# A change to a kernel

A Trainium2 kernel in raw Bass. Each change is traced through the code before it is run; then its result is given, and at the end why.

## The inputs

From the reference program:

~~~python
kernel_name = 'mk_metaformer_d2_conv_nchw128_r2_36a2cf'
~~~

The reference program's inputs, by name, type and shape:

~~~text
x: float32 [4, 64, 128, 128]
L0_conv_s_ll: float32 [64]
L0_conv_s_lh: float32 [64]
L0_conv_s_hl: float32 [64]
L0_conv_s_hh: float32 [64]
L0_conv_w1: float32 [64, 256]
L0_conv_b1: float32 [64]
L0_conv_w2: float32 [256, 64]
L0_conv_b2: float32 [256]
L0_ffn_gate_w: float32 [32, 64]
L0_ffn_gate_b: float32 [32]
L0_ffn_weight1: float32 [32, 65, 256]
L0_ffn_weight2: float32 [32, 257, 64]
L1_conv_w_ud: float32 [64, 64, 9]
L1_conv_w_du: float32 [64, 64, 9]
L1_conv_w_lr: float32 [64, 64, 9]
L1_conv_w_rl: float32 [64, 64, 9]
L1_ffn_router_w: float32 [64, 8]
L1_ffn_router_b: float32 [8]
L1_ffn_expert_w: float32 [8, 64, 64]
L1_ffn_expert_b: float32 [8, 64]
~~~

## The kernel

This version passes the check below. Parts that the changes do not touch are left out, as marked.

~~~python
import numpy as np
import concourse.bass as bass
from concourse import mybir
from contextlib import ExitStack
F32 = mybir.dt.float32
F32R = mybir.dt.float32r
BF16 = mybir.dt.bfloat16
U32 = mybir.dt.uint32
ACT = mybir.ActivationFunctionType
ALU = mybir.AluOpType
AXX = mybir.AxisListType.X
P = 128
B, C, H, W = 4, 64, 128, 128
# ... lines 14 to 21 left out
E1 = 8
# ... lines 23 to 31 left out
def wait(engine, sem, count):
    if not isinstance(count, int) or count > 0:
        engine.wait_ge(sem, count)
def settle(engine, sem):
    engine.sem_inc(sem, 1)
def pipelined(engine, step, total, unroll, lag, tail=0, head=1):
# ... lines 38 to 41 left out
            step(k, u)
    for t in range(total - tail * unroll, total + lag):
        step(t // unroll, t % unroll)
LN_EXP_SET = 6
def load_ln_exp(nc, act):
    act.add_instruction(mybir.InstLoadActFuncSet(
        act_func_set_id=LN_EXP_SET, name=nc.get_next_instruction_name(), engine=mybir.EngineType.Activation, ins=[], outs=[]))
class Chain:
    def __init__(self, engine, sem, base=0, count=0):
        self.engine, self.sem, self.base, self.count = engine, sem, base, count
    def __call__(self, instruction):
        self.count += 1
        instruction.then_inc(self.sem, 1)
        self.engine.wait_ge(self.sem, self.base + self.count)
def bcast(ap, axis, count):
    out = ap.unsqueeze(axis)
    shape = list(out.shape)
    shape[axis] = count
    return out.to_broadcast(shape)
class Mem:
    def __init__(self, nc, ctx, phase):
        self.nc, self.ctx, self.phase = nc, ctx, phase
    def sb(self, name, shape, dt=F32):
        return self.ctx.enter_context(self.nc.sbuf_tensor(f"{self.phase}_{name}", shape, dt))
    def ps(self, name, shape=(P, 512), dt=F32):
        return self.ctx.enter_context(self.nc.psum_tensor(f"{self.phase}_{name}", list(shape), dt))
    def sem(self, name):
# ... lines 69 to 74 stand in the diff
    def take(self, *shape, parts=P):
        n = int(np.prod(shape))
        v = self.tensor[0:parts, self.at:self.at + n]
        self.at += n
        assert self.at <= self.tensor.shape[1]
        if len(shape) == 1:
            return v
        names = "abcde"[:len(shape)]
        sizes = {c: s for c, s in zip(names, shape)}
        return v.rearrange(f"p ({' '.join(names)}) -> p {' '.join(names)}", **sizes)
def setup_block0(nc, g, a):
    with ExitStack() as ctx:
        m = Mem(nc, ctx, "su")
        w1n = m.sb("w1n", [C, 4, 2, C])
        w2n = m.sb("w2n", [P, 4, C + 1])
        s4 = m.sb("s4", [P, 4])
        gwn = m.sb("gwn", [E0, 2, C])
        es = m.sb("es", [P, 4])
        sg = m.sb("sg", [P, 1])
        tmp = m.sb("tmp", [P, 4, C + 1])
        bcomb = m.sb("bcomb", [P, 2, C + 1])
        gtb = m.sb("gtb", [P, 2 * E0])
        psT = m.ps("psT")
        psG = m.ps("psG")
        psB = m.ps("psB")
        loaded, ident_ready, const_ready = m.sem("loaded"), m.sem("ident"), m.sem("const")
        turned, gate_blocks, gate_centred = m.sem("turned"), m.sem("gblk"), m.sem("gcen")
        rec_ready, rec_turned, exp_ready, chain, done = (
            m.sem("rec"), m.sem("recT"), m.sem("es"), m.sem("chain"), m.sem("done"))
        NL = 2 * 8 + 1 + 4 + 1
        with nc.Block() as block:
            @block.sync
            def _(sp):
                def load(dst, src):
                    sp.dma_start(dst, src, allow_slow_non_contiguous=True).then_inc(loaded, 16)
                for h in range(2):
                    part = slice(h * C, h * C + C)
                    load(w1n[:, :, h], a["w1"].rearrange("o (j c) -> o j c", j=4))
                    load(gwn[:, h], a["gate_w"])
                    load(w2n[part, :, 0:C], a["w2"].rearrange("(j c) o -> c j o", j=4))
                    load(w2n[part, :, C:C + 1], a["b2"].rearrange("(j c o) -> c j o", j=4, o=1))
                    for j, s in enumerate(("s_ll", "s_lh", "s_hl", "s_hh")):
                        load(s4[part, j:j + 1], a[s].rearrange("(c o) -> c o", o=1))
                load(g.b1[:], a["b1"].rearrange("(c o) -> c o", o=1))
# ... lines 119 to 129 stand in the diff
                pool.memset(g.ident, 0.0).then_inc(ident_ready, 1)
                pool.wait_ge(ident_ready, 1)
                pool.affine_select(out=g.ident, in_=g.ident, compare_op=ALU.not_equal, fill=1.0,
                                   base=0, pattern=[[-1, P]], channel_multiplier=1).then_inc(ident_ready, 1)
            @block.vector
            def _(dve):
                link = Chain(dve, chain)
                link(dve.memset(g.J[:], 0.0))
                dve.memset(g.J[0:C, 0:C], 1.0 / C)
                dve.memset(g.J[C:P, C:P], 1.0 / C)
                dve.memset(g.eps[:, 0:1], EPS_C)
                dve.memset(g.eps[:, 1:2], EPS_T)
                dve.memset(gtb[:], 0.0)
                for low in g.lowS:
                    dve.memset(low[C:C + 1], 1.0)
                dve.memset(g.E[:, TOK:TOK + PAD], SENTINEL)
                dve.memset(sg[0:C], 1.0)
                link(dve.memset(sg[C:P], -1.0))
                dve.wait_ge(ident_ready, 2)
                dve.tensor_tensor(g.Cm[:], g.ident, g.J[:], ALU.subtract).then_inc(const_ready, 1)
                dve.wait_ge(loaded, 16 * NL)
                dve.scalar_tensor_tensor(tmp[:, 0], w2n[:, 1], sg[:], w2n[:, 0], ALU.mult, ALU.add)
                link(dve.scalar_tensor_tensor(tmp[:, 1], w2n[:, 3], sg[:], w2n[:, 2], ALU.mult, ALU.add))
                dve.tensor_tensor(tmp[:, 2], tmp[:, 0], tmp[:, 1], ALU.add)
                link(dve.tensor_tensor(tmp[:, 3], tmp[:, 0], tmp[:, 1], ALU.subtract))
                dve.tensor_scalar(bcomb[:], tmp[:, 2:4], 0.5, None, ALU.mult).then_inc(rec_ready, 1)
                dve.wait_ge(turned, 1)
# ... lines 157 to 196 left out
def wavelet_mixer(nc, g, a):
# ... lines 198 to 201 left out
    with ExitStack() as ctx:
# ... lines 203 to 206 left out
        s = {n: m.sem(n) for n in (
# ... lines 208 to 210 left out
        Jr, Cmr, exact_ready = m.sb("Jr", [P, P], F32R), m.sb("Cmr", [P, P], F32R), m.sem("exact")
# ... lines 212 to 214 left out
        with nc.Block() as block:
            @block.sync
            def _(sp):
                def load(k, u):
                    wait(sp, x1_out[u], k * 16)
                    settle(sp, g.settled)
                    wait(sp, s["logits"], k * U + u - U + 1)
                    wait(sp, s["tturned"], k * U + u - U + 1)
                    rows = k * (JR * U // B) + (u // B) * JR
                    for t in range(2):
                        sp.dma_start(xr[u][t * C:t * C + C].rearrange("p (j w) -> p j w", j=JR),
                                     x_src[u % B, t][:, bass.ds(rows, JR), :]).then_inc(xin[u], 16)
                def step(k, u):
                    kk, uu = back(k, u, -AHEAD, U)
                    if valid(kk, uu, U, CHUNKS):
                        load(kk, uu)
                    k3, u3 = back(k, u, S_REC, U)
                    if valid(k3, u3, U, CHUNKS):
                        wait(sp, s["x1"], k3 * U + u3 + 1)
                        sp.dma_start(g.x1s[bass.ds(k3 * U + u3, 1)].rearrange("t p n -> p (t n)"),
                                     xr[u3]).then_inc(x1_out[u3], 16)
                    k4, u4 = back(k, u, S_TOK, U)
                    if valid(k4, u4, U, CHUNKS):
                        wait(sp, s["tcopied"], k4 * U + u4 + 1)
                        rows = k4 * (JR * U // B) + (u4 // B) * JR
                        sp.dma_start(tok_dst[u4 % B][:, bass.ds(rows, JR), :],
                                     ts[u4 % 4].rearrange("p (j x) -> p j x", j=JR)
# ... lines 242 to 247 stand in the diff
                for u in range(4):
                    sp.wait_ge(tok_out[u], 16 * (CHUNKS // 4))
            @block.tensor
            def _(pe):
                pe.wait_ge(exact_ready, 1)
                def step(k, u):
                    c3, u3 = back(k, u, S_REC, U)
                    if valid(c3, u3, U, CHUNKS):
                        n = c3 * U + u3
                        wait(pe, s["low_s"], n + 1)
                        wait(pe, s["x1"], n)
                        for v in range(2):
                            last = pe.matmul(rec[:, v * (N // 2):(v + 1) * (N // 2)], g.Brec[0:C + 1, v],
                                             lowS[u3 % 2], start=True, stop=True)
                        last.then_inc(s["rec"], 1)
                    c5, u5 = back(k, u, S_TVAR, U)
                    if valid(c5, u5, U, CHUNKS) and u5 % 2 == 1:
                        pair = c5 * (U // 2) + u5 // 2
                        wait(pe, s["tsquared"], 2 * pair + 2)
                        wait(pe, s["tln"], pair)
                        for half in range(2):
                            last = pe.matmul(tv[half * C:half * C + C, :], g.J[:, C - E0:C + E0],
                                             tsq[half], start=True, stop=True)
                        last.then_inc(s["tvar"], 2)
                        wait(pe, s["glog"], pair)
                        for half in range(2):
                            last = pe.matmul(lg[half * C:half * C + C, :], g.Gc, xr[u5 - 1 + half],
# ... lines 275 to 422 left out
def expert_choice(nc, g, a):
    with ExitStack() as ctx:
# ... lines 425 to 444 left out
        chain, swap_ready, swapped, biased, exped, packed, swapped2, rows_ready, gathered = (
            m.sem(n) for n in ("chain", "swr", "sw", "nb", "exp", "pk", "sw2", "rows", "gath"))
        indexed, vln, vexp, pooled_r, poolT, pT_r, hid_r, hT_r, out_r, oT_r, outT_r, done = (
            m.sem(n) for n in ("mi", "vln", "vexp", "pool", "poolT", "pT", "hid", "hT", "out", "oT", "outT", "dn"))
# ... lines 449 to 451 left out
        with nc.Block() as block:
            @block.vector
            def _(dve):
                link = Chain(dve, chain)
# ... lines 456 to 496 left out
                mine = [own[:, :, i * K0:i * K0 + K0].unsqueeze(3).to_broadcast(shape) for i in range(2)]
                them = [oth[:, :, i * K0:i * K0 + K0].unsqueeze(2).to_broadcast(shape) for i in range(2)]
# ... lines 499 to 530 left out
                src = psp[0:C, 256:256 + E0 * B].rearrange("p (e a b) -> p a b e", e=E0, a=2)
                for h in range(2):
                    last = dve.tensor_copy(oT[0:C, :, :, h], src)
# ... lines 534 to 571 left out
            def _(pe):
# ... lines 573 to 583 left out
                pe.wait_ge(g.experts_loaded, 16 * 3)
                pooled_of = pT[0:C + 1].rearrange("p (b e) -> p e b", b=B)
                for e in range(E0):
                    for t in range(2):
                        at = (t * E0 + e) * B
                        last = pe.matmul(psh[:, at:at + B], g.W1[0:C + 1, e, t * P:t * P + P],
# ... lines 590 to 595 left out
                for e in range(E0):
                    for t in range(2):
                        last = pe.matmul(out[:, e * B:e * B + B], g.W2[:, e, t, :], hT[:, t, e * B:e * B + B],
# ... lines 599 to 605 left out
def apply_and_first_scan(nc, g, a):
# ... lines 607 to 609 left out
    with ExitStack() as ctx:
# ... lines 611 to 616 left out
        s = {n: m.sem(n) for n in ("delta", "x2", "centred", "squared", "var", "lnv", "rstd", "normed")}
# ... lines 618 to 642 left out
        with nc.Block() as block:
            @block.sync
            def _(sp):
                def load(k, b, buf):
                    wait(sp, x2_out[b], k * 16)
                    settle(sp, g.settled)
                    wait(sp, s["centred"], k * B + b - B + 1)
                    sp.dma_start(buf[b], g.x1s[bass.ds(k * B + b, 1)].rearrange("t p n -> p (t n)")
                                 ).then_inc(xin[b], 16)
                def body(k, buf, following):
                    for b in range(B):
                        if exists(k):
                            if b < 2:
                                load(k, b + 2, buf)
                            elif exists(k + 1):
                                load(k + 1, b - 2, following)
# ... lines 659 to 661 left out
                for sem in g.weight_sems:
                    sp.sem_clear(sem)
                for b in range(2):
                    load(0, b, early)
# ... lines 666 to 669 left out
            def _(pe):
# ... lines 671 to 686 left out
                def centre(k, b, buf):
                    wait(pe, s["x2"], k * B + b + 1)
                    wait(pe, s["normed"], k * B + b + 1 - B)
                    src = buf[b].rearrange("p (q v) -> p v q", v=2)
                    for h in range(2):
                        for v in range(2):
                            last = pe.matmul(xc[b][v * C:v * C + C, h * (N // 2):(h + 1) * (N // 2)],
                                             g.Cm[:, h * C:h * C + C], src[:, v], start=True, stop=True)
# ... lines 695 to 729 left out
            def _(dve):
# ... lines 731 to 750 left out
                def norm(k, b, n):
                    kk, bb = back(k, b, 1, B)
                    wait(dve, s["rstd"], n + 1)
                    at = bb * HP * WP + kk * (JR * WP)
                    dve.tensor_tensor(Xv[:, :, bass.ds(at, JR * WP)],
                                      xc[bb][:].rearrange("p (s n) -> p s n", s=2),
                                      sq[bb % 2][:].rearrange("p (s n) -> p s n", s=2), ALU.mult
# ... lines 758 to 770 left out
def scan_weights(nc, g, a, passes, in_x):
    with ExitStack() as ctx:
        m = Mem(nc, ctx, f"sw{passes[0]}")
        v = Views(g.X, 0)
        wn = {i: v.take(2, C * TAPS, parts=C) if in_x else m.sb(f"wn{i}", [C, 2, C * TAPS]) for i in passes}
        wf = [v.take(TAPS, C) if in_x else m.sb(f"wf{i}", [P, TAPS, C]) for i in range(2)]
        ident = v.take(P) if in_x else m.sb("id", [P, P])
        loads = 16 * 2 * len(passes)
        psa, psb = ([m.ps(f"{n}{i}") for i in range(2)] for n in ("a", "b"))
        loaded, idr, turned, copied, chain, done, pads = g.weight_sems
# ... lines 781 to 787 left out
        with nc.Block() as block:
            @block.sync
            def _(sp):
                for i in passes:
                    w = ("w_ud", "w_du", "w_lr", "w_rl")[i]
                    for h in range(2):
                        sp.dma_start(wn[i][:, h], a[w].rearrange("o c t -> o (c t)")).then_inc(loaded, 16)
                sp.wait_ge(loaded, loads)
            @block.tensor
            def _(pe):
                pe.wait_ge(loaded, loads)
                pe.wait_ge(idr, 1)
                for n, i in enumerate(passes):
                    wait(pe, copied, n - 1)
                    wv = wn[i][:].rearrange("o h (c t) -> o t (h c)", t=TAPS)
                    for t in range(TAPS):
                        dst = psa[n % 2][:, t * C:t * C + C] if t < A8 else psb[n % 2][:, 0:C]
                        last = pe.transpose(dst, wv[:, t], ident[0:C, 0:C])
                    last.then_inc(turned, 1)
            @block.scalar
            def _(act):
                for n in range(len(passes)):
                    act.wait_ge(turned, n + 1)
                    wait(act, done, n - 1)
                    act.activation(wf[n % 2][:, 0:A8], psa[n % 2][:].rearrange("p (t c) -> p t c", t=A8), ACT.Copy)
                    act.activation(wf[n % 2][:, A8], psb[n % 2][:, 0:C], ACT.Copy).then_inc(copied, 1)
            @block.vector
# ... lines 815 to 820 stand in the diff
                    for t in (g.Thi[i], g.Tlo[i]):
                        Tv = t[:].rearrange("p (d po c) -> p d po c", d=ND, po=2)
                        dve.memset(Tv[0:C, 0, 1, :].bitcast(F32), 0.0)
                        dve.memset(Tv[C:P, ND - 1, 0, :].bitcast(F32), 0.0)
                    dve.wait_ge(copied, n + 1)
                    for pi in range(2):
                        for dst, t0, taps in blocks(g.Thi[i][:], pi):
                            last = dve.tensor_copy(dst, wf[n % 2][pi * C:pi * C + C, t0:t0 + 2 * taps - 1:2, :])
                    link(last)
                    for pi in range(2):
                        his = blocks(g.Thi[i][:], pi)
                        for (dst, t0, taps), (hi, _, _) in zip(blocks(g.Tlo[i][:], pi), his):
# ... lines 833 to 841 stand in the diff
        ps = [m.ps(f"ps{r}") for r in range(2)]
        hi_ready, full_ready, lo_ready, conv_done, turned = g.scan_sems[i % 2]
        Xv = g.X[:].rearrange("p (s b j w) -> p s b j w", s=2, b=B, j=HP)
        def line(j, slot):
            if vertical:
                return Xv[:, slot, :, bass.ds(j, 1), :].rearrange("p b j w -> p b (j w)")
            return Xv[:, slot, :, :, bass.ds(j, 1)].rearrange("p b j w -> p b (j w)")
        def place(k, r):
            return (63 - k, 1 - r) if reverse else (k, r)
        inner = slice(2, 2 + 64)
        with nc.Block() as block:
            if i in (1, 2):
                @block.sync
# ... lines 855 to 860 stand in the diff
                    n = 2 * k + r
                    out = ps[r][:, 0:B * 64].rearrange("p (b w) -> p b w", b=B)
                    pe.wait_ge(hi_ready, n)
                    for t in (g.Tlo[i], g.Thi[i]):
                        for d in range(ND):
                            pe.matmul(out, t[:, d * P:d * P + P], g.yh[:, :, d:d + 64],
                                      start=(t is g.Tlo[i] and d == 0), stop=False)
                    pe.wait_ge(lo_ready, n)
                    for d in range(ND):
                        last = pe.matmul(out, g.Thi[i][:, d * P:d * P + P], g.yl[:, :, d:d + 64],
                                         start=False, stop=(d == ND - 1))
                    last.then_inc(conv_done, 1)
                step(0, 1)
                with pe.Fori(1, 64) as k:
                    for r in range(2):
                        step(k, r)
            @block.vector
            def _(dve):
                def split(x, n):
                    dve.wait_ge(hi_ready, n + 1)
                    wait(dve, full_ready, n + (1 if turn else 0))
                    dve.tensor_tensor(g.yl[:, :, inner], x, g.yh[:, :, inner].bitcast(F32), ALU.subtract
                                      ).then_inc(lo_ready, 1)
                def step(k, r):
                    n = 2 * k + r
                    j, slot = place(k, r)
                    x = line(j if isinstance(j, int) else dve.snap(j), slot)
# ... lines 888 to 910 left out
            if turn:
                @block.scalar
                def _(act):
                    def pair_of_rows(k):
                        act.wait_ge(full_ready, 2 * k + 2)
                        for h in range(2):
                            for v in range(2):
                                dst = Xv[h * C:h * C + C, v, :, bass.ds(63 - k, 1), :]
                                last = act.activation(dst.rearrange("p b j w -> p b (j w)"),
                                                      g.ybuf[h][v * C:v * C + C], ACT.Copy)
                        last.then_inc(turned, 1)
                    pair_of_rows(0)
                    with act.Fori(1, 64) as k:
                        pair_of_rows(k)
def top2_mixture(nc, g, a, y_out):
    G2 = 2 * E1
    BLOCKS = 6
    ROWS = BLOCKS * G2
    TILES = N // P
    TW = P + G2
    GR = 2 * TILES * 2
    EP = E1 // 2
    UNITS = 2 * EP
    PAIRS = CHUNKS // 2
    NEVER = -1.0e30
    LINKS, POOL_LINKS = 10, 5
    ND_SEM = 4 * 16
# ... lines 938 to 946 stand in the diff
        zero = m.sb("zero", [P, 1])
        x2 = [[m.sb(f"x2_{u}{i}", [P, N]) for i in range(2)] for u in range(2)]
        yo = [m.sb(f"yo{i}", [P, N]) for i in range(2)]
        nS = [[m.sb(f"nS{u}{i}", [P, N]) for i in range(2)] for u in range(2)]
        nd = [[m.sb(f"nd{u}{i}", [P, 2, N]) for i in range(2)] for u in range(2)]
        Z = [[m.sb(f"Z{i}{h}", [P, N]) for h in range(2)] for i in range(2)]
        xh, xl, Cmr = m.sb("xh", [P, N], F32R), m.sb("xl", [P, N], F32R), m.sb("Cmr", [P, P], F32R)
        sqt = m.sb("sqt", [P, 4, C])
        V, LV = (m.sb(n, [P, GR]) for n in ("V", "LV"))
        R = [m.sb(f"R{u}", [P, GR]) for u in range(2)]
        L0, L, EX, A_, F1, F2 = (m.sb(n, [P, GR, E1]) for n in ("L0", "L", "EX", "A", "F1", "F2"))
        m1, total = m.sb("m1", [P, GR]), m.sb("total", [P, GR])
        GG = m.sb("GG", [P, 2, 2 * TILES, G2])
        gp = [m.sb(f"gp{u}", [P, 2 * TILES, 3, 2, G2], F32R) for u in range(2)]
        gT = [m.sb(f"gT{i}", [ROWS, N], F32R) for i in range(2)]
        bankA, bankB = m.ps("bankA"), m.ps("bankB")
        po = [m.ps(f"po{i}") for i in range(2)]
        pg = [[m.ps(f"pg{i}{h}") for h in range(2)] for i in range(2)]
        x2_in, nd_in = ([[m.sem(f"{n}{u}{i}") for i in range(2)] for u in range(2)] for n in ("x2i", "nd"))
        y_st = m.sems("yst", 2)
        s = {n: m.sem(n) for n in (
# ... lines 968 to 975 stand in the diff
        def xview(k, u, i):
            return Xv[:, :, bass.ds((2 * u + i) * HP * WP + k * (JR * WP), JR * WP)]
        def natural(t):
            return t.rearrange("p (j w v) -> p v j w", j=JR, v=2)
        def over(t):
            return t.unsqueeze(2).to_broadcast(wide)
        def steps(engine, step, tail=0):
            pipelined(engine, step, PAIRS, 2, 4, tail=tail, head=2)
        def now(k, u):
            return valid(k, u, 2, PAIRS)
# ... lines 986 to 1001 stand in the diff
                    sp.dma_start(x2[u][i][:], g.x2s[bass.ds(k * B + 2 * u + i, 1)].rearrange("t p n -> p (t n)")
                                 ).then_inc(x2_in[u][i], 16)
                def copy_tokens(k, u, i):
                    n = (2 * k + u) * 2 + i
                    wait(sp, s["xcs"], n + 1)
                    settle(sp, g.settled)
                    wait(sp, s["z"], (n - 3) * 2 * EP)
                    for h in range(2):
                        for half in range(2):
                            sp.dma_start(nd[u][i][half * C:half * C + C, h, :],
                                         nS[u][i][h * C:h * C + C]).then_inc(nd_in[u][i], 16)
                def store_y(k, u, i):
                    wait(sp, s["y"], (2 * k + u) * 2 + i + 1)
                    settle(sp, g.settled)
                    for h in range(2):
                        sp.dma_start(x_dst[2 * u + i, h][:, bass.ds(k * JR, JR), :],
                                     yo[i][h * C:h * C + C].rearrange("p (j w) -> p j w", j=JR)
                                     ).then_inc(y_st[i], 16)
                def step(k, u):
                    ahead, before, ex, last = (back(k, u, d, 2) for d in (-2, 1, 3, 4))
                    if now(*ahead):
                        load_x2(*ahead, 0)
                    if now(*last):
                        store_y(*last, 1)
                    if now(*before):
                        copy_tokens(*before, 0)
                    if now(*ahead):
                        load_x2(*ahead, 1)
                    if now(*ex):
                        store_y(*ex, 0)
                    if now(*before):
                        copy_tokens(*before, 1)
                for u in range(2):
                    for i in range(2):
                        load_x2(0, u, i)
                steps(sp, step, tail=1)
                for i in range(2):
# ... lines 1039 to 1045 stand in the diff
                    wait(pe, s["xparts"], n + 1)
                    wait(pe, s["readA"], n)
                    pe.matmul(bankA[:], Cmr[:], xh[:], start=True, stop=False)
                    pe.matmul(bankA[:], Cmr[:], xl[:], start=False, stop=True).then_inc(s["centred"], 1)
                def tiles(k, u, i):
                    n = (2 * k + u) * 2 + i
                    wait(pe, s["xcs"], n + 1)
                    wait(pe, s["readB"], n)
                    wait(pe, s["gcopied"], n - 5)
                    for bank, t0, done in ((bankB, 2, "tiledB"), (bankA, 0, "tiledA")):
                        for t in range(2):
                            at = (t0 + t) * P
                            last = pe.matmul(bank[:, t * TW:t * TW + TW], nS[u][i][:, at:at + P], rx[:],
                                             start=True, stop=True)
                        last.then_inc(s[done], 1)
                def turn_gates(k, u, i, read):
                    wait(pe, s["gates"], 2 * k + u + 1)
                    wait(pe, s["gcopied"], (2 * k + u) * 2 + i)
                    wait(pe, s["readB"], read)
                    for t in range(TILES):
                        last = pe.transpose(bankB[0:ROWS, t * P:t * P + P],
                                            gp[u][:, i * TILES + t].rearrange("p a l e -> p (a l e)").bitcast(F32),
                                            rx[:, 0:P])
                    last.then_inc(s["turned"], 1)
                def broadcast(k, u, q):
                    i, ep = divmod(q, EP)
                    t = 2 * k + u
                    if ep == 0:
                        wait(pe, s["gcopied"], 2 * t + i + 1)
                    for h in range(2):
                        wait(pe, s["z"], (t * UNITS + q - 2) * 2 + h + 1)
                        at = h * E1 + 2 * ep
# ... lines 1078 to 1082 left out
                def experts(k, u, q):
                    i, ep = divmod(q, EP)
                    wait(pe, s["z"], ((2 * k + u) * UNITS + q) * 2 + 2)
                    for h in range(2):
                        last = pe.matmul(po[i][h * C:h * C + C, :], wexp[:, ep], Z[q % 2][h][:],
                                         start=False, stop=(ep == EP - 1), skip_group_check=True)
                    last.then_inc(s["zmm"], 1)
                def step(k, u):
# ... lines 1091 to 1093 left out
                    for q in range(UNITS):
# ... lines 1095 to 1102 left out
                        if now(*ex) and q % EP == 0:
                            biases(*ex, q // EP)
# ... lines 1105 to 1112 left out
            def _(act):
# ... lines 1114 to 1127 left out
                def read_tiles(k, u, i):
# ... lines 1129 to 1132 left out
                    for bank, t0, done, free in ((bankB, 2, "tiledB", "readB"), (bankA, 0, "tiledA", "readA")):
                        wait(act, s[done], n + 1)
                        rows = (i * TILES + t0) * 2
                        tv = bank[:, 0:2 * TW].rearrange("p (t x) -> p t x", t=2)
                        for t in range(2):
                            for h in range(2):
                                r = rows + 2 * t + h
                                act.activation(sqt[:, 2 * t + h], tv[:, t, h * C:h * C + C], ACT.Square,
                                               accum_out=V[:, r:r + 1]).then_inc(act_chain, 1)
                        act.activation(L0[:, rows:rows + 4, :].rearrange("p (t h) e -> p t (h e)", h=2),
                                       tv[:, :, P:TW], ACT.Copy).then_inc(s["logits"], 1)
                        act.wait_ge(act_chain, (n + 1) * 8 - (4 if t0 else 0))
# ... lines 1145 to 1152 left out
                def copy_gates(k, u, i):
                    n = (2 * k + u) * 2 + i
                    wait(act, s["turned"], n + 1)
                    wait(act, s["zmm"], (n - 1) * EP)
                    act.activation(gT[i][:], bankB[0:ROWS, :], ACT.Copy).then_inc(s["gcopied"], 1)
# ... lines 1158 to 1180 left out
            def _(pool):
# ... lines 1182 to 1187 left out
                def scale(k, u):
# ... lines 1189 to 1193 left out
                    pool.tensor_tensor(L[:], L[:], rbias[:].unsqueeze(1).to_broadcast(wide), ALU.add
                                       ).then_inc(s["scaled"], 1)
                def weigh(k, u):
                    t = 2 * k + u
                    link = Chain(pool, pool_chain, base=t * POOL_LINKS)
# ... lines 1199 to 1202 left out
                def split(k, u):
                    t = 2 * k + u
                    link = Chain(pool, pool_chain, base=t * POOL_LINKS, count=1)
                    wait(pool, s["inverse"], t + 1)
                    wait(pool, s["turned"], 2 * t - 2)
                    plain = GG[:, 1].rearrange("p t (h e) -> p (t h) e", h=2)
                    scaled = GG[:, 0].rearrange("p t (h e) -> p (t h) e", h=2)
                    both = GG[:].rearrange("p k t e -> p t k e")
                    none = zero[:].unsqueeze(2).unsqueeze(3).to_broadcast(list(both.shape))
                    link(pool.tensor_tensor(plain, F1[:], over(total[:]), ALU.mult))
                    link(pool.tensor_tensor(scaled, plain, over(R[u][:]), ALU.mult))
                    link(pool.tensor_tensor(gp[u][:, :, 0:2, 0], both, none, ALU.add))
                    link(pool.tensor_tensor(gp[u][:, :, 0:2, 1], both, gp[u][:, :, 0:2, 0].bitcast(F32), ALU.subtract))
                    pool.tensor_tensor(gp[u][:, :, 2], gp[u][:, :, 1].bitcast(F32), none, ALU.add).then_inc(s["gates"], 1)
                def step(k, u):
                    after, before = back(k, u, -1, 2), back(k, u, 1, 2)
                    if now(k, u):
                        low_part(k, u, 1)
                    if now(*before):
                        weigh(*before)
                    if now(*after):
                        low_part(*after, 0)
                    if now(k, u):
                        scale(k, u)
                    if now(*before):
                        split(*before)
                pool.wait_ge(prep_done, 1)
                low_part(0, 0, 0)
                steps(pool, step, tail=1)
# ... lines 1232 to 1239 stand in the diff
                    dve.memset(rev[:, e:e + 1], float(E1 - e))
                link(dve.memset(sel[:].bitcast(F32), 0.0))
                link(dve.memset(bias[:].bitcast(F32), 0.0))
                link(dve.tensor_tensor(r16[:], rx[0:ROWS, 0:G2], rx[0:ROWS, G2:2 * G2], ALU.add))
                for q in range(2, BLOCKS):
# ... lines 1245 to 1251 stand in the diff
                dve.tensor_copy(bias[2 * G2:4 * G2], bhi[2 * G2:4 * G2].bitcast(F32))
                link(dve.tensor_tensor(bias[4 * G2:ROWS], flat[4 * G2:ROWS], bhi[4 * G2:ROWS].bitcast(F32),
                                       ALU.subtract))
                dve.memset(m1[:], 0.0).then_inc(prep_done, 1)
                dve.wait_ge(prep_done, 1)
                def x3(k, u, i):
                    wait(dve, x2_in[u][i], k * 16 + 16)
                    xv = xview(k, u, i).rearrange("p v (j w) -> p v j w", j=JR)
                    dve.tensor_tensor(xv, natural(x2[u][i][:]), xv, ALU.add).then_inc(s["x3"], 1)
                def z_of(k, u, q, h):
                    i, ep = divmod(q, EP)
                    t = 2 * k + u
                    wait(dve, s["bcast"], (t * UNITS + q) * 2 + h + 1)
                    wait(dve, s["zmm"], t * UNITS + q - 1)
                    if ep == 0 and h == 0:
                        wait(dve, nd_in[u][i], (k + 1) * ND_SEM)
                    dve.tensor_tensor(Z[q % 2][h][:], pg[q % 2][h][:], nd[u][i][:, h, :], ALU.mult
                                      ).then_inc(s["z"], 1)
                def y_of(k, u, i):
                    n = (2 * k + u) * 2 + i
                    wait(dve, s["zmm"], (n + 1) * EP)
                    wait(dve, y_st[i], (2 * k + u) * 32)
                    dve.tensor_tensor(natural(yo[i][:]), po[i][:].rearrange("p (v j w) -> p v j w", v=2, j=JR),
                                      xview(k, u, i).rearrange("p v (j w) -> p v j w", j=JR), ALU.add
                                      ).then_inc(s["y"], 1)
                def choose(k, u, n):
                    t = 2 * k + u
                    revb = rev[:].unsqueeze(1).to_broadcast(wide)
                    def linked(instruction, count):
                        instruction.then_inc(chain, 1)
                    def before(count):
                        dve.wait_ge(chain, t * LINKS + count)
# ... lines 1284 to 1327 left out
                    for q in range(UNITS):
                        if now(*after) and q == 6:
                            x3(*after, 0)
                        if now(k, u) and q == 1:
                            x3(k, u, 1)
                        if now(*last) and q == 0:
                            y_of(*last, 1)
                        if now(*ex) and q == 5:
                            y_of(*ex, 0)
                        for h in range(2):
                            if now(*ex):
                                z_of(*ex, q, h)
                            if now(*before):
                                for n in slots[q][h]:
                                    choose(*before, n)
                x3(0, 0, 0)
                steps(dve, step, tail=1)
class Shared:
    pass
def metaformer_kernel(nc, a, out):
    g = Shared()
    with ExitStack() as ctx:
        m = Mem(nc, ctx, "g")
        g.x1s = nc.dram_tensor("x1s", [CHUNKS, P, N], F32).ap()
        g.x1tok = nc.dram_tensor("x1tok", [B, HP, W, P], F32).ap()
        g.x2s = nc.dram_tensor("x2s", [CHUNKS, P, N], F32).ap()
        g.Cm, g.J = m.sb("Cm", [P, P]), m.sb("J", [P, P])
# ... lines 1355 to 1360 stand in the diff
        v = Views(g.X, 0)
        g.xr = [v.take(N) for _ in range(8)]
        g.sq, g.rr, g.nn, g.tsq = ([v.take(N) for _ in range(2)] for _ in range(4))
        g.lowS = [v.take(N // 2, parts=C + 1) for _ in range(2)]
        g.ts = [v.take(N) for _ in range(4)]
        g.trs = v.take(N)
        v = Views(g.X, 2 * (TOK + PAD))
        g.W1, g.W2 = v.take(E0, HID), v.take(E0, 2, C)
        g.ident, g.Alow, g.Brec, g.Gc = v.take(P), v.take(2, C), v.take(2, P), v.take(2 * E0)
        g.w2bias = v.take(C, parts=E0)
        g.small_at = v.at
        with ExitStack() as early:
            me = Mem(nc, early, "g")
            g.E = me.sb("E", [P, 2 * TOK + PAD])
            setup_block0(nc, g, a)
            wavelet_mixer(nc, g, a)
            g.D = me.sb("D", [P, B, P])
            expert_choice(nc, g, a)
            g.Thi, g.Tlo = ({0: me.sb(n, [P, ND * P], F32R)} for n in ("Th", "Tl"))
            g.yh, g.yl = me.sb("yh0", [P, B, 68], F32R), me.sb("yl0", [P, B, 68], F32R)
            scan_weights(nc, g, a, (0,), True)
            apply_and_first_scan(nc, g, a)
        with ExitStack() as mid:
            mm = Mem(nc, mid, "g")
            g.Thi, g.Tlo = ({i: mm.sb(f"{n}{i}", [P, ND * P], F32R) for i in (1, 2, 3)} for n in ("Thi", "Tlo"))
            g.yh, g.yl = mm.sb("yh", [P, B, 68], F32R), mm.sb("yl", [P, B, 68], F32R)
# ... lines 1387 to 1393 stand in the diff
           "b2": "L0_conv_b2", "gate_w": "L0_ffn_gate_w", "gate_b": "L0_ffn_gate_b",
           "weight1": "L0_ffn_weight1", "weight2": "L0_ffn_weight2", "w_ud": "L1_conv_w_ud",
           "w_du": "L1_conv_w_du", "w_lr": "L1_conv_w_lr", "w_rl": "L1_conv_w_rl",
           "router_w": "L1_ffn_router_w", "router_b": "L1_ffn_router_b",
           "expert_w": "L1_ffn_expert_w", "expert_b": "L1_ffn_expert_b"}
def kernel(**inputs):
    import concourse.bacc as bacc
    from concourse.bass_utils import run_bass_kernel_spmd
    nc = bacc.Bacc("TRN2", target_bir_lowering=False, num_devices=1)
    arrays, args = {}, {}
    for short, name in _INPUTS.items():
        arr = np.ascontiguousarray(inputs[name])
        arrays[f"in_{name}"] = arr
        args[short] = nc.dram_tensor(f"in_{name}", arr.shape, mybir.dt.from_np(arr.dtype),
                                     kind="ExternalInput").ap()
    y = nc.dram_tensor("y", (B, C, H, W), F32, kind="ExternalOutput").ap()
    metaformer_kernel(nc, args, y)
    return run_bass_kernel_spmd(nc, [arrays], core_ids=[0]).results[0]["y"]
~~~

## The check

Each version is built for the chip and then run in the instruction-level simulator with its race detector on. The run must end, and the outputs must be finite and agree with the reference within bounds. A version can fail by a data race, a semaphore race, a deadlock, NaN or inf, wrong values, a read of memory that it has not written, or a refusal by the build. The simulator fills memory that was never written with NaN and refuses most reads of bytes that still belong to an earlier tile.

## Change 1, to the kernel above

~~~diff
--- before.py
+++ after.py
@@ -69,6 +69,16 @@
         return self.ctx.enter_context(self.nc.semaphore(f"{self.phase}_{name}"))
     def sems(self, name, n):
         return [self.sem(f"{name}{i}") for i in range(n)]
+MIX_LOADS = 2 + 12 + 1 + 2
+def load_mixture(sp, g, a):
+    def load(dst, src):
+        sp.dma_start(dst, src, allow_slow_non_contiguous=True).then_inc(g.mix_loaded, 16)
+    for h in range(2):
+        load(g.wexp[h * C:h * C + C], a["expert_w"][h:E1:2].rearrange("p d c -> d p c"))
+        load(g.rt[h * C:h * C + C, h * E1:h * E1 + E1], a["router_w"])
+    for q in range(12):
+        load(g.bn[q * E1:q * E1 + E1], a["expert_b"])
+    load(g.rbias[:], a["router_b"].rearrange("(o e) -> o e", o=1).to_broadcast([P, E1]))
 class Views:
     def __init__(self, tensor, at):
         self.tensor, self.at = tensor, at
@@ -119,11 +129,6 @@
                 for q in range(4):
                     load(g.gate_b[q * E0:q * E0 + E0, :], a["gate_b"].rearrange("(e o) -> e o", o=1))
                 load(g.w2bias, a["weight2"][:, HID:HID + 1, :].rearrange("e h o -> e (h o)"))
-                sp.dma_start(g.W1[0:C + 1], a["weight1"].rearrange("e d h -> d e h")
-                             ).then_inc(g.experts_loaded, 16)
-                for t in range(2):
-                    sp.dma_start(g.W2[:, :, t, :], a["weight2"][:, t * P:t * P + P, :].rearrange(
-                        "e p o -> p e o")).then_inc(g.experts_loaded, 16)
                 sp.wait_ge(loaded, 16 * NL)
             @block.gpsimd
             def _(pool):
@@ -242,6 +247,11 @@
                                      ).then_inc(tok_out[u4 % 4], 16)
                 for u in range(AHEAD):
                     load(0, u)
+                sp.dma_start(g.W1[0:C + 1], a["weight1"].rearrange("e d h -> d e h")
+                             ).then_inc(g.experts_loaded, 16)
+                for t in range(2):
+                    sp.dma_start(g.W2[:, :, t, :], a["weight2"][:, t * P:t * P + P, :].rearrange(
+                        "e p o -> p e o")).then_inc(g.experts_loaded, 16)
                 pipelined(sp, step, CHUNKS, U, LAG, tail=1)
                 for u in range(U):
                     sp.wait_ge(x1_out[u], 16 * (CHUNKS // U))
@@ -815,6 +825,8 @@
             def _(dve):
                 link = Chain(dve, chain)
                 dve.tensor_tensor(ident[:], g.Cm[:], g.J[:], ALU.add).then_inc(idr, 1)
+                if not in_x:
+                    dve.memset(g.rt[:], 0.0).then_inc(pads, 1)
                 for t in (g.yh, g.yl):
                     dve.memset(t[:].bitcast(F32), 0.0).then_inc(pads, 1)
                 for n, i in enumerate(passes):
@@ -833,9 +845,9 @@
                             last = dve.tensor_tensor(dst, wf[n % 2][pi * C:pi * C + C, t0:t0 + 2 * taps - 1:2, :],
                                                      hi.bitcast(F32), ALU.subtract)
                     last.then_inc(done, 1)
-                dve.wait_ge(pads, 2)
+                dve.wait_ge(pads, 2 if in_x else 3)
                 dve.wait_ge(done, len(passes))
-def scan_pass(nc, g, i):
+def scan_pass(nc, g, a, i):
     vertical, reverse, turn = i < 2, i % 2 == 1, i == 1
     with ExitStack() as ctx:
         m = Mem(nc, ctx, f"s{i}")
@@ -855,6 +867,8 @@
                 def _(sp):
                     for sem in g.scan_sems[1 - i % 2]:
                         sp.sem_clear(sem)
+                    if i == 2:
+                        load_mixture(sp, g, a)
             @block.tensor
             def _(pe):
                 def step(k, r):
@@ -938,9 +952,8 @@
     with ExitStack() as ctx:
         m = Mem(nc, ctx, "tm")
         rx = m.sb("rx", [P, TW])
-        rbias, rev = m.sb("rbias", [P, E1]), m.sb("rev", [P, E1])
-        wexp = m.sb("wexp", [P, EP, C])
-        bn, bb = m.sb("bn", [ROWS, C]), m.sb("bb", [ROWS, 2, C])
+        rev, bb = m.sb("rev", [P, E1]), m.sb("bb", [ROWS, 2, C])
+        rbias, wexp, bn = g.rbias, g.wexp, g.bn
         bhi, bias = m.sb("bhi", [ROWS, 2 * C], F32R), m.sb("bias", [ROWS, 2 * C], F32R)
         r16, hmask = m.sb("r16", [ROWS, G2]), m.sb("hmask", [ROWS, 2])
         sel = m.sb("sel", [ROWS, G2, C], F32R)
@@ -968,8 +981,8 @@
             "x3", "xhigh", "xparts", "centred", "xcs", "tiledA", "tiledB", "readA", "readB", "lnv", "rstd", "logits",
             "logits_used", "scaled", "shifted", "exp", "chosen", "weighed", "inverse", "gates",
             "turned", "gcopied", "bcast", "z", "zmm", "y")}
-        chain, pool_chain, act_chain, chain0, ld, prep, prep_done = (
-            m.sem(n) for n in ("chain", "pchain", "achain", "chain0", "ld", "prep", "prepd"))
+        chain, pool_chain, act_chain, chain0, prep_done = (
+            m.sem(n) for n in ("chain", "pchain", "achain", "chain0", "prepd"))
         Xv = g.X[:].rearrange("p (s n) -> p s n", s=2)
         x_dst = y_out.rearrange("b c (j t) w -> b t c j w", t=2)
         wide = [P, GR, E1]
@@ -986,16 +999,6 @@
         with nc.Block() as block:
             @block.sync
             def _(sp):
-                def load(dst, src):
-                    sp.dma_start(dst, src, allow_slow_non_contiguous=True).then_inc(ld, 16)
-                for h in range(2):
-                    load(wexp[h * C:h * C + C], a["expert_w"][h:E1:2].rearrange("p d c -> d p c"))
-                for q in range(BLOCKS * 2):
-                    load(bn[q * E1:q * E1 + E1], a["expert_b"])
-                load(rbias[:], a["router_b"].rearrange("(o e) -> o e", o=1).to_broadcast([P, E1]))
-                sp.wait_ge(prep, 1)
-                for h in range(2):
-                    load(rx[h * C:h * C + C, P + h * E1:P + h * E1 + E1], a["router_w"])
                 def load_x2(k, u, i):
                     wait(sp, s["x3"], (2 * k + u) * 2 + i - 3)
                     settle(sp, g.settled)
@@ -1039,7 +1042,6 @@
                     sp.wait_ge(y_st[i], 16 * 2 * PAIRS)
             @block.tensor
             def _(pe):
-                pe.wait_ge(ld, 16 * (2 + BLOCKS * 2 + 1 + 2))
                 pe.wait_ge(prep_done, 1)
                 def centre(k, u, i):
                     n = (2 * k + u) * 2 + i
@@ -1232,8 +1234,8 @@
             @block.vector
             def _(dve):
                 link = Chain(dve, chain0)
-                link(dve.memset(rx[:, P:TW], 0.0))
-                dve.memset(zero[:], 0.0).then_inc(prep, 1)
+                dve.memset(zero[:], 0.0)
+                dve.tensor_copy(rx[:, P:TW], g.rt[:])
                 link(dve.tensor_tensor(rx[:, 0:P], g.Cm[:], g.J[:], ALU.add))
                 dve.tensor_copy(Cmr[:], g.Cm[:])
                 for e in range(E1):
@@ -1245,7 +1247,7 @@
                     link(dve.tensor_tensor(r16[:], r16[:], rx[0:ROWS, q * G2:(q + 1) * G2], ALU.add))
                 dve.tensor_copy(sel[0:2 * G2], bcast(r16[0:2 * G2], 2, C))
                 link(dve.tensor_reduce(hmask[:], r16[:].rearrange("p (h e) -> p h e", h=2), AXX, ALU.add))
-                dve.wait_ge(ld, 16 * (2 + BLOCKS * 2 + 1 + 2))
+                dve.wait_ge(g.mix_loaded, 16 * MIX_LOADS)
                 link(dve.tensor_tensor(bb[:], bcast(bn[:], 1, 2), bcast(hmask[:], 2, C), ALU.mult))
                 flat = bb[:].rearrange("p h c -> p (h c)")
                 link(dve.tensor_copy(bhi[:], flat))
@@ -1355,6 +1357,8 @@
         g.eps = m.sb("eps", [P, 2])
         g.b1, g.gate_b = m.sb("b1", [C, 1]), m.sb("gate_b", [P, 1])
         g.experts_loaded, g.settled = m.sem("experts_loaded"), m.sem("settled")
+        g.wexp, g.bn = m.sb("wexp", [P, E1 // 2, C]), m.sb("bn", [12 * E1, C])
+        g.rbias, g.rt, g.mix_loaded = m.sb("rbias", [P, E1]), m.sb("rt", [P, 2 * E1]), m.sem("mix_loaded")
         g.weight_sems = [m.sem(f"w_{n}") for n in ("ld", "id", "tn", "cp", "ch", "dn", "pads")]
         g.scan_sems = [[m.sem(f"{n}{r}") for n in ("hi", "full", "lo", "conv", "turned")] for r in range(2)]
         g.X = m.sb("X", [P, 2 * SLOT])
@@ -1387,7 +1391,7 @@
             g.ybuf = [mm.sb(f"yb{r}", [P, B, 64]) for r in range(2)]
             scan_weights(nc, g, a, (1, 2, 3), False)
             for i in (1, 2, 3):
-                scan_pass(nc, g, i)
+                scan_pass(nc, g, a, i)
         top2_mixture(nc, g, a, out)
 _INPUTS = {"x": "x", "s_ll": "L0_conv_s_ll", "s_lh": "L0_conv_s_lh", "s_hl": "L0_conv_s_hl",
            "s_hh": "L0_conv_s_hh", "w1": "L0_conv_w1", "b1": "L0_conv_b1", "w2": "L0_conv_w2",
~~~

### Trace

1. Hunks in diff order.
 - H1 adds `MIX_LOADS = 2 + 12 + 1 + 2` and `load_mixture`, which writes `g.wexp`, `g.rt`, `g.bn`, `g.rbias` and increments `g.mix_loaded`.
 - H2 and H3 move the `g.W1` and `g.W2` DMAs (3 x 16 on `g.experts_loaded`) from `setup_block0` to `wavelet_mixer`, after the first `load(0, u)` calls.
 - H4 adds a memset of `g.rt` with an increment of `pads` when `not in_x`. H5 makes the final `pads` wait 2 or 3, and `scan_pass` takes `a`.
 - H6 calls `load_mixture` in the sync block of pass 2.
 - H7 takes `rbias`, `wexp`, `bn` from `g`. H8 drops the semaphores `ld` and `prep`.
 - H9 removes the mixture loads from the last phase. H10 removes the PE wait on `ld`.
 - H11 replaces the memset of `rx[:, P:TW]` by `dve.tensor_copy(rx[:, P:TW], g.rt[:])`.
 - H12 replaces the DVE wait on `ld` by one on `g.mix_loaded`.
 - H13 allocates the new tensors and the semaphore. H14 passes `a`.

2. Counts in `load_mixture`. The `h` loop makes two `wexp` and two `rt` loads, the `q` loop makes 12 `bn` loads, and `rbias` is one: 17 in all. `MIX_LOADS` is 2+12+1+2 = 17, so the full value is 272. The only wait is `dve.wait_ge(g.mix_loaded, 16 * MIX_LOADS)`, the whole total, so sharing one semaphore among 17 DMAs is harmless there. The call runs once, at `i == 2`, and `if i in (1, 2)` gives that pass a sync block.

3. Shapes. `expert_w[h:E1:2]` has 4 experts, giving `[64, 4, 64]` for `wexp[h*64:h*64+64]` of `[P, 4, C]`. `bn` has 12*8 = 96 rows, which equals ROWS = 6*16. `rt[h*64:..., h*8:h*8+8]` has 64 rows by 8 columns, the same block formerly written to `rx[..., P + h*E1:...]`. `rt` is `[P, 16]` and `rx[:, P:TW]` is 16 wide. All agree.

4. Expert weights moved. Could something use `g.W1` before it lands? The reader is PE in `expert_choice`, behind `pe.wait_ge(g.experts_loaded, 16 * 3)`. Three DMAs give 48, so 48 means all landed. Destinations lie in the view starting at `2 * (TOK + PAD)`; `g.xr` and its companions start at 0 and total 8N+8N+N+4N+N = 22N columns. The layout is as before, and the printed setup code writes neither W1 nor W2. The DMAs sit on SP between `load(0, u)` and `pipelined`, with no wait of their own, so they block nothing.

5. `pads`. For the first `scan_weights`, `in_x` is True: increments 2, wait 2. Then `for sem in g.weight_sems: sp.sem_clear(sem)` zeroes it. The second call gives one for `rt` and two for `yh`, `yl`: 3, wait 3. The `rt` memset is therefore complete before that block ends, while the DMAs into `rt` are issued two blocks later, in pass 2. Memset and load are ordered. The off-diagonal zeros of `rt` also exist, so every byte copied by the `tensor_copy` has a writer.

6. Lifetime of destinations. `g.wexp`, `g.bn`, `g.rbias`, `g.rt` come from `m` in `metaformer_kernel`, the outermost stack, and are open through every phase. DMAs still in flight when pass 2 ends hit no recycled slot.

7. Readers of `wexp`, `rbias`, `bn`. PE lost its `ld` wait but keeps `pe.wait_ge(prep_done, 1)`. `prep_done` is incremented by `dve.memset(m1[:], 0.0).then_inc(prep_done, 1)`, which DVE issues after its wait on `g.mix_loaded`. PE is thus behind all 17 loads. Pool has `pool.wait_ge(prep_done, 1)` before `scale` reads `rbias`. `bn` is read by the `bb` instruction, directly after the `mix_loaded` wait. These three are covered.

8. Reader of `rt`. The DVE stream begins, fully printed: `dve.memset(zero[:], 0.0)`, `dve.tensor_copy(rx[:, P:TW], g.rt[:])`, `link(dve.tensor_tensor(rx[:, 0:P], ...))`, and so on through `hmask`; only then `dve.wait_ge(g.mix_loaded, 272)`. So the copy reads `rt` before the wait. Does an earlier wait order it? In `load_mixture` the DMAs only increment `g.mix_loaded`, and the pass 2 sync block issues them with no wait before it ends. `mix_loaded` is a name that this change creates, so no left-out, unchanged line can wait on it; the diff shows one wait in all, the one after the copy.

9. Could the end of a block supply the order? SP reaches the end after issuing, and the Trainium skill's page on DMA says that the ordering a kernel author has is the completion semaphore, where only the full increment shows that the data landed. For these DMAs of SP, an engine meeting at a block end proves issue, not landing. Pass 3 has no sync block and waits on no DMA. In practice two scans of 127 steps give the transfers ample time, so the values read would be right, but elapsed time is not an order. The two `router_w` DMAs write `rt` and the DVE copy reads it with nothing between: a write and read race, present in the dependency graph on every schedule.

10. Formerly the pair was guarded differently: `load(rx...)` followed `prep`, and both users of `rx` columns P:TW waited on `ld`. Later users of `rx` on PE still wait on `prep_done`, so only the new copy is exposed.

11. Chain around the copy. The copy is unlinked, and the next instruction writes `rx[:, 0:P]`, disjoint columns. Its first consumers in PE come after `prep_done`, whose increment sits on a later DVE instruction, and several DVE links lie between. `zero` is a plain memset, read by Pool after `prep_done`. Nothing printed still reads `prep` or `ld`.

12. Space. The globals grow by 1024 + 256 + 32 + 64 = 1376 bytes per partition in the early and middle phases; the last phase gains only `rt`, 64 bytes. SLOT, TOK and PAD are in left-out lines, so the total cannot be formed. One global semaphore is added and two local ones removed.

13. Weighing. Counts, shapes, lifetimes and the expert-weight move close. The one open place is step 8: the `rt` read ahead of the only `mix_loaded` wait. The values would most likely be correct, so the forecast failure is the race detector reporting a data race between the router DMA write of `g.rt` and the DVE copy. What remains for a pass is a block end that also waits for outstanding DMAs, which no printed line shows.

Verdict before the run: it fails with a data race (chance of passing: 10 in 100).

### Result

The version failed with a data race.

~~~text
RaceCondition: Single-core race (core 0)
READ(g_rt) without proper synchronization with prior op WRITE(g_rt) that updates g_mix_loaded to 32, but this READ only waited on g_mix_loaded >= 0. The prior op is SDMA packets on HWDGE queue of SP (qSPDynamicHW) engines 0,1,2,3,4,5,6,7,8,9,10,11,12,13,14,15 (#416 on engine 0).
Prior Instruction I-5253 :  SP DMACopy out=[dt.float32@g_rt_set:[[16, 64], [1, 8]]] in=[dt.float32@in_L1_ffn_router_w_set:[[8, 64], [1, 8]]] queue=qSPDynamicHW mode=Copy oob_is_err=True cce_op=AluOpType.bypass single_packet=False ant_dge_precooked=False  update:S[g_mix_loaded]+=16
Current Instruction I-7681 : DVE TensorCopy out=[dt.float32@tm_rx_set+128:[[144, 128], [1, 16]]] in=[dt.float32@g_rt_set:[[16, 128], [1, 16]]] 
~~~

## Trying a fix

Step 8 already found this fault. The READ is I-7681, the DVE copy of g.rt into rx, having waited on g_mix_loaded >= 0; the WRITE is I-5253, a router_w DMA that updates the semaphore to 32. The copy needs the full 272 first, so the existing wait belongs ahead of it.

~~~diff
--- before.py
+++ after.py
@@ -1236,4 +1236,5 @@
                 link = Chain(dve, chain0)
                 dve.memset(zero[:], 0.0)
+                dve.wait_ge(g.mix_loaded, 16 * MIX_LOADS)
                 dve.tensor_copy(rx[:, P:TW], g.rt[:])
                 link(dve.tensor_tensor(rx[:, 0:P], g.Cm[:], g.J[:], ALU.add))
@@ -1248,5 +1249,4 @@
                 dve.tensor_copy(sel[0:2 * G2], bcast(r16[0:2 * G2], 2, C))
                 link(dve.tensor_reduce(hmask[:], r16[:].rearrange("p (h e) -> p h e", h=2), AXX, ALU.add))
-                dve.wait_ge(g.mix_loaded, 16 * MIX_LOADS)
                 link(dve.tensor_tensor(bb[:], bcast(bn[:], 1, 2), bcast(hmask[:], 2, C), ALU.mult))
                 flat = bb[:].rearrange("p h c -> p (h c)")
~~~

All 17 loads add up to 272, so the moved wait puts both router_w writes before the copy. The bb instruction still follows it on DVE, and prep_done still follows for PE and Pool. No semaphore count changes, no space is added, and SP issued the loads in pass 2, so no cycle arises. The remaining risk is a second fault behind this one, in a left-out line that reads rx or a moved tensor early. Chance of passing: 91 in 100.

The patched version passed the check.

The pass confirms that the moved wait removes the reported race and that no second fault was hidden behind it in this check; the patched version was not run on a chip. The patch cures the fault and keeps every hunk's purpose. It gives up a possible overlap: the DVE instructions from the `rx` copy to `hmask` can no longer run while the loads are still landing. The hunks were not tested one by one.

## Why change 1 failed

The deciding rule comes from the DMA page of the Trainium skill: only the completion semaphore at its full increment shows landed data.

Before the change no on-chip copy stood between. The `router_w` DMAs wrote `rx` itself after `prep`, and PE waited for the full `ld`.

On a chip the order is missing too, but passes 2 and 3 lie between the issue and the read, so stale bytes are unlikely (not run).

The trace in hindsight. The forecast before the run was right, by the right cause, and step 8 decided it. The message is in line with step 9's claim that block ends do not order the DMAs, which had rested on the Trainium skill and on no printed barrier code. It names the `h = 0` load; the same lack for `h = 1` follows from the code, and the patched version's wait covers both.

Step 10 is false in "both users of `rx` columns P:TW waited on `ld`". The printed code has one reader of columns 128 to 143, the PE matmul with `rx[:]` in `tiles`. The printed DVE reads of `rx` end at column 96.

Step 12's open doubt about space is settled: the build went through.

To carry over. When loads move to an earlier phase and an on-chip copy replaces a direct DMA into the final tile, check that the wait for the loads' full semaphore count is ordered before that copy, either on the copying engine itself or on another engine whose later signal the copy waits for, and not merely before the next reader of another loaded tensor.
